# A change to a kernel

A Trainium2 kernel in raw Bass. Each change is traced through the code before it is run; then its result is given, and at the end why.

## The inputs

The reference program's inputs, by name, type and shape:

~~~text
x: float32 [8, 256, 1024]
condB_coeff: float32 [8]
itok_B_2_6: int32 [8]
mask_Bx4096x4096_ik1: int32 [8, 1024, 1024]
L0_cond_W: float32 [1024, 1024]
L0_cond_b: float32 [1024]
L1_cond_W_gate: float32 [2752, 1024]
L1_cond_W_up: float32 [2752, 1024]
L1_cond_W_down: float32 [1024, 2752]
L1_cond_A_gate: float32 [1, 16, 16, 1024]
L1_cond_B_gate: float32 [1, 16, 2752, 16]
L1_cond_A_up: float32 [1, 16, 16, 1024]
L1_cond_B_up: float32 [1, 16, 2752, 16]
L1_cond_A_down: float32 [1, 16, 16, 2752]
L1_cond_B_down: float32 [1, 16, 1024, 16]
~~~

## The kernel

This version passes the check below. Parts that the changes do not touch are left out, as marked.

~~~python
from contextlib import ExitStack
import numpy as np
import concourse.bass as bass
from concourse import mybir
P = 128
B, S, H, F, ADAPTERS, RANK = 8, 256, 1024, 2752, 16, 16
LORA_SCALE = 0.5
BLOCKS, HALVES = 2, 2
N = HALVES * S
HT = H // P
KQ = HT // 2
FT = -(-F // P)
# ... lines 13 to 21 left out
DR = 2 * RANK
S_RING, M_RING, W_RING, S_BANKS = 4, 5, 3, 6
# ... lines 24 to 44 left out
EARLY = [(name, k) for name in ("b11", "b21") for k in range(KQ)]
T4_ORDER = (2, 3, 0, 1)
LATER = [(name, k) for name in ("b12", "b22", "t1", "t2") for k in range(KQ)]
LATER += [("t4", 2), ("t4", 3)] + [("t3", k) for k in range(KQ)] + [("t4", 0), ("t4", 1)]
MADE = [(name, k) for k in range(KQ) for name in ("t3", "t2", "t1")] + [("t4", k) for k in T4_ORDER]
# ... lines 50 to 52 left out
TILE_OF = {"b11": (0, 0), "b21": (KQ, 0), "b12": (0, 1), "b22": (KQ, 1), "t2": (0, 0), "t4": (KQ, 0)}
# ... lines 54 to 80 left out
def pe_order():
    order = [("s", m) for m in range(2 * len(first_stage_order()))]
    for s in range(BLOCKS):
        order += [("h", s, 0, o) for o in range(KQ)]
        for o in range(KQ, HT):
            order += [("h", s, 0, o)] + [("ta", s, 0, 2 * (o - KQ) + i) for i in range(2)]
        for o in range(HT):
            if o == KQ + 1:
# ... lines 89 to 106 left out
class Plan:
    def __init__(self):
# ... lines 109 to 112 left out
        for key in order:
            if key[0] == "h" and key[2:] == (0, 0):
                for u in PLAIN:
                    self.items.append(("g", key[1], 0, u))
                    self.done[self.items[-1]] = self.done["h", key[1], 1, KQ - 1 if u in PLAIN[:2] else HT - 1]
# ... lines 118 to 128 left out
    def place_items(self):
        self.slot, self.slot_free = {}, {}
        cell_user, last = {}, -1
        for key in self.items:
            cells = self.next_cells(last, key[0] != "d", D_RING)
            last = cells[-1]
            self.slot[key] = cells[0] // len(cells)
# ... lines 136 to 178 left out
def build(nc, x, mask, coeff, w0, bias, wgu, wgu_half, wd, wd_left, a_gu, a_down, b_gu, b_down, idx, ident, own,
# ... lines 180 to 184 left out
    at, done, slot_of, entry = plan.index, plan.done, plan.slot, plan.entry
# ... lines 186 to 190 left out
    with ExitStack() as ctx:
        def sb(stack, name, shape, dt):
            return stack.enter_context(nc.sbuf_tensor(name, shape, dt))
        def sem(name):
            return ctx.enter_context(nc.semaphore(name))
        def sems(name, n):
            return [sem(f"{name}{i}") for i in range(n)]
# ... lines 198 to 200 left out
        ident_sb = sb(ctx, "ident_sb", [P, P], f32)
        bias_sb = sb(ctx, "bias_sb", [P, HT], f32)
        coeff_sb = sb(ctx, "coeff_sb", [P, B], f32)
        coeff2 = sb(ctx, "coeff2", [P, B], f32)
        ncoeff = sb(ctx, "ncoeff", [P, B], f32)
# ... lines 206 to 209 left out
        with ExitStack() as first:
            xs = [sb(first, f"xs{s}", [P, HT * 2, 2 * N], f32r) for s in range(BLOCKS)]
            m_raw = sb(first, "m_raw", [P, M_RING, H], f32)
            m_hi = sb(first, "m_hi", [P, S_RING, H], f32r)
            m_lo = sb(first, "m_lo", [P, S_RING, H], f32r)
            w_in = sb(first, "w_in", [P, W_RING, H], f32)
# ... lines 216 to 220 left out
        m_raw_i = m_raw[:, :, :].bitcast(i32)
        with ExitStack() as ring:
# ... lines 223 to 225 left out
            with ExitStack() as gate:
                op_b = sb(gate, "op_b", [P, 7 * KQ * 2, N], f32r)
# ... lines 228 to 246 left out
                with ExitStack() as early:
                    a_in = sb(early, "a_in", [P, 8, H // P * RANK], f32)
# ... lines 249 to 260 left out
        def wide(t, slot):
            return t[:, 2 * slot:2 * slot + 2, :].rearrange("p a n -> p (a n)")
        def slot_ap(t, key):
            if key[0] == "d":
                return t[:, slot_of[key], :]
            return wide(t, slot_of[key])
        def raw_ap(g, name):
            if g[0] == "g":
                return wide(raw, entry[g, name])
            return raw[:, entry[g, name], :]
        def op_at(name, k, low):
            return (OPERANDS.index("t4" if name == "b12" else name) * KQ + k) * 2 + low
        def opd_at(seg, name, kp, low):
            return ((((seg + 1) % 2) * 7 + OPERAND_AT.index(name)) * SEGK + kp) * 2 + low
        def opd_sem(seg, name, kp):
            return (seg % 2 * 7 + STORED[name]) * SEGK + kp
        def opd_turn(s, seg):
            return s * ((SEGS + 1 - seg % 2) // 2) + seg // 2 + 1
        pe_done = sem("pe_done")
        coeff_in, ident_in, late_in, idx_in = sem("coeff_in"), sem("ident_in"), sem("late_in"), sem("idx_in")
        coeffs_ready = sem("coeffs_ready")
        x0_loaded, x_loaded = sems("x0_loaded", 2 * HT), sems("x_loaded", XIN_RING)
# ... lines 283 to 288 stand in the diff
        fx_loaded = dict(zip([*range(11), 15, "e0", "e1"], x0_loaded))
        form_t, form_h, form_l = sem("form_t"), sem("form_h"), sem("form_l")
        raw_loaded = sems("raw_loaded", D_RAW)
        s_made, hi_ready, lo_ready = sem("s_made"), sem("hi_ready"), sem("lo_ready")
        a_loaded, ad_loaded, b_loaded = sem("a_loaded"), sem("ad_loaded"), sems("b_loaded", 2)
        lw_h, lw_l = sem("lw_h"), sem("lw_l")
        bw_h, bw_l = sem("bw_h"), sem("bw_l")
        ta_low, ta_sum, ta_own, t_hi = (sem(n) for n in ("ta_low", "ta_sum", "ta_own", "t_hi"))
        t_ready, t_neg_ready, t_moved = sem("t_ready"), sem("t_neg_ready"), sem("t_moved")
        copied, c_made, silu_made, a_made = sem("copied"), sem("c_made"), sem("silu_made"), sem("a_made")
        tm, ot_h, ot_l = sem("tm"), sem("ot_h"), sem("ot_l")
        ot_stored = sems("ot_stored", OT_RING)
        a21_h, a21_l = sem("a21_h"), sem("a21_l")
        td_low, td_sum, td_pick, td_hi, td_ready = (sem(n) for n in ("td_low", "td_sum", "td_pick", "td_hi", "td_ready"))
        opd_loaded = sems("opd_loaded", 28)
# ... lines 304 to 309 stand in the diff
                return base + {"c11": 1, "c12": 2}[name]
            return base + {"c12": 1, "c22": 2}[name]
        def copy_count(s, f, name):
            return s * ((PAIRS - 1) * 3 + 1) + 3 * (f - 1) + {"p1": 1, "p5": 2, "p6": 3}[name]
        def silu_count(s, f, half):
            return s * (PAIRS * 2 + 2) + 2 * f + (1 + half if f in (0, PAIRS) else 2 - half)
        a_count = silu_count
        def d_count(s, seg, hp, u):
            return ((s * SEGS + seg) * HP + hp) * len(ADDED) + ADDED.index(u) + 1
        def left_count(s, hp):
            return s * HP + hp + 1
        def bd_turn(s, hp):
            return s * (HP // 2) + hp // 2 + 1
        ot_index, ot_slot, ot_before, ot_turn = {}, {}, {}, {}
        stored, slot_user = [0] * OT_RING, {}
        for s in range(BLOCKS):
            names = [(s, kp, n) for kp in range(KP) for n in (KP_ENTRIES if kp else FIRST_KP_ENTRIES)] + [(s, KP, "b12"), (s, KP, "b11")]
            for i, e in enumerate(names):
                slot = (i + 1) % OT_RING
                ot_index[e], ot_slot[e], ot_before[e] = len(ot_index), slot, slot_user.get(slot)
                slot_user[slot] = e
                ot_turn[e] = stored[slot]
                stored[slot] += e[1] < KP and e[2] != "b12"
# ... lines 333 to 368 left out
        def lw_use(key):
            s = key[1]
            return s * (HALVES * KQ + FT) + (key[2] * KQ + key[3] // 2 if key[0] == "ta" else HALVES * KQ + key[2])
# ... lines 372 to 383 left out
        last_s = done["s", len(chunks) - 1]
        first_half_end = len(chunks) // 2 - 1
        def last_down(s):
            return done["d", s, SEGS - 1, HP - 1, PRODUCTS[-1]]
        def last_left(s):
            return done["l", s, HT - 1]
        def last_user_of_form(s):
            return last_s if s == 0 else last_down(s - 1)
        steps_after = first_tile_steps()
        block = ctx.enter_context(nc.Block())
        @block.sync
        def _(sp):
            def x_dma(j):
                s, h, k = j // (2 * HT), j // HT % 2, j % HT
                if j < 2 * HT:
                    sp.dma_start(x_first[:, j, :], x[s, h, k, :, :]).then_inc(x0_loaded[j], 16)
                    return
                n = j - 2 * HT
                if n >= XIN_RING:
                    sp.wait_ge(xl_ready, j - XIN_RING + 1)
                sp.dma_start(x_in[:, n % XIN_RING, :], x[s, h, k, :, :]).then_inc(x_loaded[n % XIN_RING], 16)
# ... lines 405 to 415 stand in the diff
                    sp.wait_ge(lo_ready, plan.entry_after[g, name])
                quad = {"a11": 0, "a21": 1, "a22": 2, "a12": 3}.get(name)
                if g[0] == "l":
                    src = wd_left[g[2], :, :]
                elif g[0] == "d":
                    src = wd[g[2], g[3], quad, :, :]
                elif g[2] == PAIRS:
                    src = wgu_half[int(name == "a12"), :, :]
                else:
                    src = wgu[g[2], quad, :, :]
                sp.dma_start(raw_ap(g, name), src).then_inc(raw_loaded[plan.load_turn[g, name][0]], 16)
            def x1_dma(cell, name, k, s):
                o, h = TILE_OF[name]
                sp.dma_start(fx_ap(cell), x1_d[s, o + k, h, :, :]).then_inc(fx_loaded[cell], 16)
            def early_dma(s, i):
                if i >= 2:
                    sp.wait_ge(form_l, form_count(s, *EARLY[i - 2]))
                elif s:
                    sp.wait_ge(pe_done, last_left(s - 1))
                else:
                    for q in range(X1_RING):
                        sp.wait_ge(x1_stored[q], 16 * x1_store_counts(0)[q])
                x1_dma(f"e{i % 2}", *EARLY[i], s)
            def later_dma(s, name, k):
                cell = STAGED[name, k]
                if name == "t4":
                    sp.wait_ge(form_l, form_count(s, *(EARLY[6 + k] if k < 2 else ("t1", k))))
                elif s and cell in CELL_ROW:
# ... lines 444 to 453 stand in the diff
                x_dma(j)
            sp.dma_start(bias_sb[:, :], bias).then_inc(late_in, 16)
            sp.dma_start(own_sb[:, :], own).then_inc(late_in, 16)
            sp.dma_start(pick[:, :], pick_rows).then_inc(late_in, 16)
            w_dma(1)
            mask_dma(2)
            mask_dma(3)
            x_dma(HT)
            w_dma(2)
            mask_dma(4)
            x_dma(HT + 1)
            for m in range(M_RING, len(chunks)):
                if m % 2 == 0 and m // 2 >= W_RING:
                    w_dma(m // 2)
                mask_dma(m)
                if m % 2 == 0 and HT + 2 <= HT + (m - 4) // 2 < 4 * HT:
                    x_dma(HT + (m - 4) // 2)
                if m - 5 in EARLY_AT_CHUNK:
                    early_dma(0, EARLY_AT_CHUNK[m - 5])
            for m in range(len(chunks), len(chunks) + 5):
                if m - 5 in EARLY_AT_CHUNK:
                    early_dma(0, EARLY_AT_CHUNK[m - 5])
            sp.wait_ge(pe_done, done["s", first_half_end])
            for s in range(BLOCKS):
# ... lines 478 to 482 left out
                for i in range(X1_RING):
                    sp.wait_ge(x1_stored[i], 16 * x1_store_counts(s)[i])
                sp.wait_ge(pe_done, last_left(s - 1) if s else last_s)
                for name in ("b12", "b22", "t2"):
                    for k in range(KQ):
# ... lines 488 to 490 left out
                for k in range(KQ):
# ... lines 492 to 506 left out
        def _(pool):
            def store_entry(e):
                pool.wait_ge(ot_l, ot_index[e] + 1)
                s, kp, name = e
                slot = ot_slot[e]
                pool.dma_start(ops_d[s, kp, STORED[name], :, :], ot[:, 2 * slot:2 * slot + 2, :].rearrange("p a n -> p (a n)")
                               ).then_inc(ot_stored[slot], 16)
# ... lines 514 to 518 left out
            def load_b_gu(adapter, c):
                tile = b_in[c % 2][:, :, :].rearrange("p (x g) n -> p x g n", g=2)
                cols = slice(2 * P * c, 2 * P * (c + 1))
                for q in range(3):
                    for b in range(4):
                        half, row = b // 2, b % 2
                        src = b_gu[ds(adapter[b], 1), :, :, cols].rearrange("a r g n -> (a r) g n")
                        at_row = [slice(q * R2 + i * RANK, q * R2 + (i + 1) * RANK) for i in (row, half)]
# ... lines 527 to 529 left out
                        for g, slot in enumerate((half, row)):
                            pool.dma_start(tile[at_row[g], slot, g, :], src[:, g, :]).then_inc(b_loaded[c % 2], 16)
            def t_rows(half, q, b, cols):
                r = q * R2 + b * RANK
                return t_up[half][r:r + RANK, cols * S:(cols + 1) * S]
# ... lines 535 to 620 left out
                    load_operand(s, 1, u)
                load_b_down(adapter, s, 0)
                for u in PRODUCTS[3:]:
                    load_operand(s, 1, u)
                load_b_down(adapter, s, 1)
                for seg in range(2, SEGS):
                    for u in PRODUCTS:
                        pool.wait_ge(pe_done, done["d", s, seg - 2, HP - 1, u])
                        load_operand(s, seg, u)
                        if seg == 2 and u in ("p6", "p7"):
                            load_b_down(adapter, s, 2 + int(u == "p7"))
                    if seg > 2 or s == BLOCKS - 1:
                        continue
                    adapter = adapters(s + 1)
                    pool.wait_ge(lo_ready, at["l", s, HT - 1] + 1)
                    pool.wait_ge(bw_l, (s + 1) * FT)
                    load_a_gu(adapter)
                    load_b_gu(adapter, 0)
                    pool.wait_ge(td_ready, 2 * HALVES * (s + 1))
                    load_a_down(adapter)
        @block.scalar
# ... lines 642 to 658 stand in the diff
                    act.wait_ge(x0_loaded[j], 16)
                    src = x_first[:, j, :]
                else:
                    n = j - 2 * HT
                    if n == 0:
                        act.wait_ge(xl_ready, 2 * HT)
                    act.wait_ge(x_loaded[n % XIN_RING], 16 * (n // XIN_RING + 1))
                    src = x_in[:, n % XIN_RING, :]
                copy(xs[s][:, 2 * k, h * N:(h + 1) * N], src).then_inc(xh_ready, 1)
            def finish_x1(q):
                s, o, h = tiles1[q]
                act.wait_ge(pe_done, done["s", 2 * q + 1])
                if q >= X1_RING:
                    act.wait_ge(x1_stored[q % X1_RING], 16 * (q // X1_RING))
                nc.scalar.activation(x1_out[:, q % X1_RING, :], ps[q % S_BANKS][:, :], ACT.Identity, bias=bias_sb[:, o:o + 1]
                                     ).then_inc(x1_made, 1)
            def form_hi(s, name, k):
                if name in ("t1", "t2", "t3", "t4"):
                    act.wait_ge(form_t, made_count(s, name, k))
                    if name == "t4":
                        act.wait_ge(pe_done, done["ta", s, 1, k])
# ... lines 680 to 688 left out
                copy(op_b[:, op_at(name, k, 0), :], form_src(name, k)).then_inc(form_h, 1)
            def lora_a(key):
# ... lines 691 to 693 left out
                if key[0] == "ta":
# ... lines 695 to 698 left out
                    copy(dst, src).then_inc(lw_h, 1)
                else:
# ... lines 701 to 704 left out
                    copy(dst[:, :, 0, :], src)
                    copy(dst[:, :, 1, :], src).then_inc(lw_h, 1)
            def lora_b(s, f):
# ... lines 708 to 713 left out
                copy((b_w if f else b_first)[:, :, :], b_in[c % 2][:, :, f % 2 * P:(f % 2 + 1) * P]).then_inc(bw_h, 1)
            def prep(key):
                if plan.slot_free[key]:
                    act.wait_ge(pe_done, plan.slot_free[key])
                if key[0] == "l":
                    _, s, h = key
                    hp, cols = h // 2, slice(h % 2 * P, (h % 2 + 1) * P)
                    act.wait_ge(bd_loaded[hp % 2], 16 * 8 * bd_turn(s, hp))
                    tile = wide(lo, slot_of[key]).rearrange("p (b n) -> p b n", n=P)
                    copy(tile[TR:P, :, :], bd_in[TR:P, hp % 2, :, cols])
                    cell, turn = plan.load_turn[plan.group(key), "a"]
                    act.wait_ge(raw_loaded[cell], 16 * turn)
                    copy(wide(hi, slot_of[key])[:, 0:2 * P], raw_ap(plan.group(key), "a")).then_inc(hi_ready, 1)
# ... lines 727 to 737 left out
                copy(slot_ap(hi, key), src).then_inc(hi_ready, 1)
            def operand_hi(e, src):
# ... lines 740 to 747 left out
                copy(ot[:, 2 * ot_slot[e], :], src).then_inc(ot_h, 1)
            def t_gu_sum(s, half):
# ... lines 750 to 755 left out
                copy(u2[0:2 * R2, :], ps[6 + half][2 * R2:4 * R2, :]).then_inc(ta_low, 1)
            def t_gu_own(s, half):
                act.wait_ge(ta_sum, 2 * s + half + 1)
                for b in range(2):
                    cols = slice(b * S, (b + 1) * S)
                    nc.scalar.activation(u2[0:2 * R2, cols], g2[0:2 * R2, cols], ACT.Copy, scale=own_sb[:, b:b + 1]
                                         ).then_inc(ta_own, 1)
            def t_gu_high(s, half):
                act.wait_ge(ta_own, 2 * (2 * s + half + 1))
                for dst, r in ((t_gate[half], 0), (t_up[half], R2)):
                    copy(dst[0:R2, :], u2[r:r + R2, :])
                    copy(dst[R2:2 * R2, :], u2[r:r + R2, :]).then_inc(t_hi, 1)
            def t_gu_neg(s):
                act.wait_ge(pe_done, done["r", s, 1])
                act.wait_ge(t_ready, 4 * s + 4)
                nc.scalar.activation(t_neg[:, :], t_up[1][:, :], ACT.Copy, scale=-1.0).then_inc(t_neg_ready, 1)
            def first_result(s, half):
# ... lines 773 to 777 left out
                act.wait_ge(form_l, form_count(s, *(("t3", KQ - 1) if half else ("t1", 1))))
# ... lines 779 to 783 left out
            def store(s, hp, u):
                row, half = {"p3": (0, 1), "p7": (1, 1), "p2": (0, 0), "p4": (1, 0)}[u]
                h, cols = 2 * hp + row, slice(half * N, (half + 1) * N)
                act.wait_ge(d_added, d_count(s, SEGS - 1, hp, u))
                act.dma_start(out[s, h, :, cols], acc[:, h, cols]).then_inc(out_stored[h], 16)
            def seed_down(key):
# ... lines 790 to 799 left out
                copy(ps[3 * (g % 2) + 2][:, :], ps[3 * (g % 2)][:, :]).then_inc(d_seeded, 1)
            def t_down_low(s, half):
# ... lines 802 to 805 left out
                for b in range(2):
                    r, cols = 2 * DR * b, slice(b * S, (b + 1) * S)
                    nc.scalar.activation(td_w[r:r + DR, 0, cols], ps[6 + half][r + DR:r + 2 * DR, cols], ACT.Copy,
                                         scale=LORA_SCALE).then_inc(td_low, 1)
            def t_down_hi(s, half):
                act.wait_ge(td_sum, 2 * (HALVES * s + half + 1))
                copy(td_h[:, :], td_w[0:DR, 1, :]).then_inc(td_hi, 1)
            def evict(key):
                _, s, f, u = key
                act.wait_ge(pe_done, done[key])
                if u == "p1" or u == "q1":
# ... lines 817 to 820 left out
                    copy(p1c[:, :] if u == "q1" else ps[3 * (f % 2) + 2][:, :], ps[3 * (f % 2)][:, :]).then_inc(copied, 1)
# ... lines 822 to 829 left out
                elif u == "p5":
                    if f > 1:
                        act.wait_ge(c_made, c_count(s, f - 1, "c22"))
                    else:
                        act.wait_ge(form_l, form_count(s, "t4", KQ - 1))
                    copy(p5c[:, :], ps[3 * (f % 2) + 1][:, :]).then_inc(copied, 1)
                    lora_a(("td", s, f - 1))
                elif u == "p6":
                    copy(u2c[:, :], ps[3 * (f % 2)][:, :]).then_inc(copied, 1)
# ... lines 839 to 846 left out
                elif u == "p2":
                    act.wait_ge(a_made, a_count(s, f - 1, 0))
                    nc.scalar.activation(g1[:, :], ps[3 * (f % 2) + 2][:, :], ACT.Silu).then_inc(silu_made, 1)
                    act.wait_ge(a_made, a_count(s, f, 1))
                    operand_hi((s, f // 2, ("b12", "b22")[f % 2]), odd_or_even(f))
                if u == "p4":
                    act.wait_ge(a_made, a_count(s, f, 0))
                    operand_hi((s, f // 2, ("b11", "b21")[f % 2]), a32[:, 0, :])
                    lora_b(s, f + 1)
                if u in ("q2", "q4"):
                    half = int(u == "q4")
                    gate, silu = ((g1, u2), (g2, p5c))[half]
                    act.wait_ge(c_made, c_count(s, f, ("c11", "c12")[half]))
                    nc.scalar.activation(silu[HALF:P, :], gate[0:HALF, :], ACT.Silu).then_inc(silu_made, 1)
                    if u == "q2":
                        half_tile_hi(s, 0)
                        lora_a(("td", s, PAIRS))
            def half_tile_hi(s, half):
                act.wait_ge(a_made, a_count(s, PAIRS, half))
                cols = slice(half * N, (half + 1) * N)
                copy(act21[0:HALF, cols], a32[0:HALF, 0, :])
# ... lines 868 to 880 stand in the diff
                sign(m)
            for m in (2, 3):
                matrix_hi(m)
            sign(4)
            act.wait_ge(late_in, 16 * 3)
            for m in range(len(chunks)):
                if m % 2:
                    finish_x1(m // 2)
                if m + 5 < len(chunks):
                    sign(m + 5)
                if m + 4 < len(chunks):
                    matrix_hi(m + 4)
                if m % 2 == 0 and m // 2 < 3 * HT:
                    x_hi(HT + m // 2)
                if m in EARLY_AT_CHUNK:
                    form_hi(0, *EARLY[EARLY_AT_CHUNK[m]])
                if m == len(chunks) - 3:
                    for key in plan.items[:G_RING]:
                        prep(key)
            ready = G_RING
            for key in plan.events:
# ... lines 902 to 929 left out
                    form_hi(key[1] + 1, *EARLY[EARLY_AT_DOWN[key[3:]]])
                if key[0] == "d" and key[2] == 0 and key[3:] in T_DOWN_AT:
                    step, *args = T_DOWN_AT[key[3:]]
                    if step == "low":
                        t_down_low(key[1], *args)
                    elif step == "hi":
                        t_down_hi(key[1], *args)
                if key[0] == "d" and key[2] == SEGS - 1:
                    late = {"p1": ("p2", 1), "p5": ("p4", 1), "p7": ("p3", 0), "p4": ("p7", 0)}.get(key[4])
                    if late and key[3] >= late[1]:
                        store(key[1], key[3] - late[1], late[0])
                    if key[3:] == (HP - 1, "p4"):
                        store(key[1], HP - 1, "p2")
                        store(key[1], HP - 1, "p4")
            for h in range(HT):
                act.wait_ge(out_stored[h], 32 * BLOCKS)
        @block.vector
        def _(dve):
            def sub(o, a, b):
                return nc.vector.tensor_tensor(o, a, b, ALU.subtract)
            def add(o, a, b):
# ... lines 951 to 969 stand in the diff
                src = x_first[:, j, :] if s == 0 else x_in[:, (j - 2 * HT) % XIN_RING, :]
                cols = slice(h * N, (h + 1) * N)
                sub(xs[s][:, 2 * k + 1, cols], src, xs[s][:, 2 * k, cols]).then_inc(xl_ready, 1)
            def form_make(s, name, k):
                out = fx_ap(later_cell(name, k))
                t2_ap = fx_ap(later_cell("t2", k))
                if name == "t3":
                    dve.wait_ge(form_l, form_count(s, "b22", k))
                    end = sub(out, fx_ap(STAGED["b22", k]), out)
                elif name == "t2":
                    dve.wait_ge(fx_loaded[STAGED["t2", k]], 16 * fx_turn[s, "later", "t2", k])
                    dve.wait_ge(form_t, made_count(s, "t3", k))
                    end = add(out, fx_ap(later_cell("t3", k)), out)
                else:
                    if name == "t4":
                        dve.wait_ge(fx_loaded[STAGED["t4", k]], 16 * fx_turn[s, "later", "t4", k])
                    dve.wait_ge(form_t, made_count(s, "t2", k))
                    end = sub(out, out, t2_ap)
                end.then_inc(form_t, 1)
            def form_lo(s, name, k):
                dve.wait_ge(form_h, form_count(s, name, k))
                sub(op_b[:, op_at(name, k, 1), :], form_src(name, k), op_b[:, op_at(name, k, 0), :]).then_inc(form_l, 1)
            def lora_a(key):
                r = lw_slot(key)
                dve.wait_ge(lw_h, lw_use(key) + 1)
                if key[0] == "ta":
# ... lines 996 to 998 left out
                    sub(tile[:, :, 1, :, :], src, tile[:, :, 0, :, :]).then_inc(lw_l, 1)
                else:
# ... lines 1001 to 1003 left out
                    sub(tile[:, :, 2, :], src, tile[:, :, 0, :])
                    sub(tile[:, :, 3, :], src, tile[:, :, 1, :]).then_inc(lw_l, 1)
            def lora_b(s, f):
                dve.wait_ge(bw_h, s * FT + f + 1)
                q, tile = slice(R2, 2 * R2), b_w if f else b_first
                sub(tile[q, :, :], b_in[f // 2 % 2][q, :, f % 2 * P:(f % 2 + 1) * P], tile[q, :, :]).then_inc(bw_l, 1)
# ... lines 1010 to 1013 left out
            def make_first(g):
# ... lines 1015 to 1017 left out
                if first == "sum":
                    add(raw_ap(g, "sum"), raw_in(g, "a11"), raw_in(g, "a12")).then_inc(s_made, 1)
# ... lines 1020 to 1022 left out
                add(raw_ap(g, "s1"), raw_in(g, "a21"), raw_in(g, "a22")).then_inc(s_made, 1)
                sub(raw_ap(g, "a21"), raw_in(g, "a11"), raw_ap(g, "a21")).then_inc(s_made, 1)
            def make_second(g):
                dve.wait_ge(s_made, plan.made[g, "s3"])
                dve.wait_ge(lo_ready, at[(*g, "p1")] + 1)
                sub(raw_ap(g, "a11"), raw_ap(g, "s1"), raw_ap(g, "a11")).then_inc(s_made, 1)
# ... lines 1029 to 1031 left out
                sub(raw_ap(g, "s4"), raw_in(g, "a12"), raw_ap(g, "a11")).then_inc(s_made, 1)
            def prep(key):
                g, n = plan.group(key), at[key]
                if key[0] == "l":
# ... lines 1036 to 1039 left out
                    for b in range(4):
                        sub(tile[0:HALF, b, :], src[0:HALF, P:2 * P], high[0:HALF, P:2 * P])
                    cols = slice(h % 2 * P, (h % 2 + 1) * P)
                    sub(tile[HALF:TR, :, :], bd_in[TR:P, h // 2 % 2, :, cols], tile[TR:P, :, :])
                    sub(high[:, 2 * P:3 * P], src[:, 0:P], high[:, 0:P]).then_inc(lo_ready, 1)
                else:
# ... lines 1046 to 1052 left out
                    sub(slot_ap(lo, key), src, slot_ap(hi, key)).then_inc(lo_ready, 1)
                if n + 1 < len(plan.items) and plan.items[n + 1][-1] in ("p1", "q1") and key[-1] != PLAIN[-1]:
                    make_first(plan.group(plan.items[n + 1]))
            def operand_lo(e, src):
                dve.wait_ge(ot_h, ot_index[e] + 1)
                slot = 2 * ot_slot[e]
                sub(ot[:, slot + 1, :], src, ot[:, slot, :]).then_inc(ot_l, 1)
            def t_gu_sum(s, half):
# ... lines 1061 to 1065 left out
                add(g2[0:2 * R2, :], ps[6 + half][0:2 * R2, :], u2[0:2 * R2, :]).then_inc(ta_sum, 1)
            def t_gu_low(s, half):
                m = 2 * s + half
                for i, (dst, r) in enumerate(((t_gate[half], 0), (t_up[half], R2))):
                    dve.wait_ge(t_hi, 2 * m + i + 1)
                    sub(dst[2 * R2:3 * R2, :], u2[r:r + R2, :], dst[r:r + R2, :]).then_inc(t_ready, 1)
            def first_result(s, half):
                if half:
                    dve.wait_ge(form_l, form_count(s, "t3", KQ - 1))
# ... lines 1075 to 1078 left out
                if half:
                    dve.wait_ge(a_made, a_count(s, 0, 1))
                    sub(t_sum[:, :], a32[:, 1, :], a32[:, 0, :]).then_inc(tm, 1)
                    operand_lo((s, 0, "t1"), t_sum[:, :])
            def t_down_sum(s, half, b):
                n = HALVES * s + half
                dve.wait_ge(td_low, 2 * (n + 1))
                r, cols = 2 * DR * b, slice(b * S, (b + 1) * S)
                nc.vector.scalar_tensor_tensor(
                    out=td_w[0:DR, 1, cols], in0=ps[6 + half][r:r + DR, cols], scalar=LORA_SCALE,
                    in1=td_w[r:r + DR, 0, cols], op0=ALU.mult, op1=ALU.add).then_inc(td_sum, 1)
# ... lines 1090 to 1094 left out
            def t_down_ready(s, half, i):
# ... lines 1096 to 1099 left out
                nc.vector.scalar_tensor_tensor(
                    out=act_t[r:r + DR, half * N:(half + 1) * N], in0=td_h[:, :], scalar=pick[:, 1:2],
                    in1=td_w[0:DR, 0, :], op0=ALU.mult, op1=ALU.add).then_inc(td_ready, 1)
            def evict(key):
# ... lines 1104 to 1115 left out
                elif u == "p3":
                    if f == 2:
                        dve.wait_ge(t_moved, 16 * 12 * (s + 1))
                        sub(t_neg[:, :], t_up[0][:, :], t_up[1][:, :]).then_inc(t_neg_ready, 1)
# ... lines 1120 to 1122 left out
                    add(g2[:, :], u2c[:, :], y_ps[:, :]).then_inc(c_made, 1)
                elif u == "p7":
                    dve.wait_ge(pe_done, done[key])
                    dve.wait_ge(copied, copy_count(s, f, "p5"))
                    add(u2[:, :], x_ps[:, :], p5c[:, :]).then_inc(c_made, 1)
# ... lines 1128 to 1137 left out
                if u == "p4":
# ... lines 1139 to 1147 left out
                    if f % 2:
                        dve.wait_ge(ot_l, ot_index[s, kp, "b21"] + 1)
                        sub(a32[:, 1, :], a_odd[:, :], a32[:, 1, :]).then_inc(tm, 1)
                        sub(t_sum[:, :], a_odd[:, :], t_sum[:, :]).then_inc(tm, 1)
                        dve.wait_ge(tm, tm_count(s, kp, "t2"))
                        sub(a32[:, 0, :], a32[:, 0, :], t_sum[:, :]).then_inc(tm, 1)
                    elif f < PAIRS - 1:
                        sub(t_sum[:, :], a32[:, 1, :], a32[:, 0, :]).then_inc(tm, 1)
                    lora_b(s, f + 1)
                if u in ("q2", "q4"):
# ... lines 1158 to 1161 left out
                    add(gate[:, :], first[:, :], second[:, :]).then_inc(c_made, 1)
# ... lines 1163 to 1171 left out
            def half_tile_lo(s, half):
                dve.wait_ge(a_made, a_count(s, PAIRS, half))
                dve.wait_ge(a21_h, HALVES * s + half + 1)
                cols = slice(half * N, (half + 1) * N)
                sub(act21[HALF:P, cols], a32[0:HALF, 0, :], act21[0:HALF, cols]).then_inc(a21_l, 1)
            def add_down(key):
                _, s, seg, hp, u = key
                g = (s * SEGS + seg) * HP + hp
                x_ps, y_ps, z_ps = ps[3 * (g % 2)], ps[3 * (g % 2) + 1], ps[3 * (g % 2) + 2]
                bank = {"p5": y_ps, "p3": y_ps, "p2": z_ps}.get(u, x_ps)
                row, half = {"p5": (1, 1), "p6": (0, 1), "p3": (0, 1), "p7": (1, 1), "p2": (0, 0),
                             "p4": (1, 0)}[u]
                if seg == 0 and u in ("p5", "p6"):
                    dve.wait_ge(acc_loaded[2 * hp + row], 16 * (s + 1))
                dve.wait_ge(pe_done, done["l", s, 2 * hp] if (seg, u) == (LEFT_SEG, "p3") else done[key])
                if d_count(s, seg, hp, u) > 1:
                    dve.wait_ge(d_added, d_count(s, seg, hp, u) - 1)
                if (seg, u) == (LEFT_SEG + 1, "p5"):
                    dve.wait_ge(left_added, left_count(s, hp))
                dst = acc[:, 2 * hp + row, half * N:(half + 1) * N]
                add(dst, dst, bank[:, :]).then_inc(d_added, 1)
            def add_left(s, hp):
                dve.wait_ge(pe_done, done["l", s, 2 * hp + 1])
                dve.wait_ge(d_added, d_count(s, LEFT_SEG, hp, "p7"))
                dst = acc[:, 2 * hp + 1, N:2 * N]
                add(dst, dst, ps[6 + hp % 2][:, :]).then_inc(left_added, 1)
# ... lines 1198 to 1211 stand in the diff
                form_matrix(m)
            for m in (2, 3):
                matrix_lo(m)
            form_matrix(4)
            dve.wait_ge(late_in, 16 * 3)
            for m in range(len(chunks)):
                if m + 5 < len(chunks):
                    form_matrix(m + 5)
                if m + 4 < len(chunks):
                    matrix_lo(m + 4)
                if m % 2 == 0 and m // 2 < 3 * HT:
                    x_lo(HT + m // 2)
                if m in EARLY_AT_CHUNK:
                    form_lo(0, *EARLY[EARLY_AT_CHUNK[m]])
                if m == len(chunks) - 3:
                    for key in plan.items[:G_RING]:
                        prep(key)
            ready = G_RING
            for key in plan.events:
                if key[0] == "g":
# ... lines 1232 to 1264 left out
                    elif kind == "result":
                        first_result(s, *args)
                if key[0] == "d" and key[2] == SEGS - 1 and key[1] < BLOCKS - 1 and key[3:] in EARLY_AT_DOWN:
                    form_lo(key[1] + 1, *EARLY[EARLY_AT_DOWN[key[3:]]])
                if key[0] == "d" and key[2] == 0 and key[3:] in T_DOWN_AT:
                    step, *args = T_DOWN_AT[key[3:]]
                    if step == "sum":
                        t_down_sum(key[1], *args)
                    elif step == "hi":
                        t_down_pick(key[1], *args)
                    elif step == "ready":
                        t_down_ready(key[1], *args)
        @block.tensor
        def _(pe):
            mm = nc.tensor.matmul
            def mm_new(dst, weight, v, start=False, stop=False):
                return mm(dst, weight, v, start=start, stop=stop)
            def mm_on(dst, weight, v, start=False, stop=False):
                return mm(dst, weight, v, start=False, stop=stop, skip_group_check=True)
            def stage0(m):
                s, o, b = chunks[m]
# ... lines 1286 to 1295 stand in the diff
                    mm_to(dst, m_hi[:, slot, w], xs[s][:, 2 * k, cols], start=k == 0 and m % 2 == 0)
                    mm_to(dst, m_hi[:, slot, w], xs[s][:, 2 * k + 1, cols])
                    end = mm_to(dst, m_lo[:, slot, w], xs[s][:, 2 * k, cols], stop=k == HT - 1)
                end.then_inc(pe_done, 1)
            def first_part(s, half, o):
                k, name = o % KQ, (("b11", "b12"), ("b21", "b22"))[o // KQ][half]
                if o == 0 and half == 0 and s:
                    pe.wait_ge(d_added, d_count(s - 1, SEGS - 1, HP - 1, "p2"))
                elif o == 0 and half == 0:
                    pe.wait_ge(x1_made, len(tiles1) - 2)
                elif o == 0 and s == 0:
                    pe.wait_ge(x1_made, len(tiles1))
                pe.wait_ge(form_l, form_count(s, name, k))
                w, i = slice(k * P, (k + 1) * P), op_at(name, k, 0)
                for row in range(2):
                    key = ("g", s, 0, PLAIN[2 * (o // KQ) + row])
                    if half == 0:
                        pe.wait_ge(lo_ready, at[key] + 1)
                    dst, high, low = first_bank(row, half), slot_ap(hi, key), slot_ap(lo, key)
                    mm_new(dst[:, :], high[:, w], op_b[:, i, :], start=o == 0)
                    mm_new(dst[:, :], high[:, w], op_b[:, i + 1, :])
# ... lines 1317 to 1324 left out
            def gate_up(s, f, u):
# ... lines 1326 to 1365 left out
                for k in range(KQ):
                    if f == 1:
                        pe.wait_ge(form_l, form_count(s, name, k))
                    w, i = slice(k * P, (k + 1) * P), op_at(name, k, 0)
                    mm_to(dst[:, :], high[:, w], op_b[:, i, :], start=first and k == 0)
                    mm_to(dst[:, :], high[:, w], op_b[:, i + 1, :])
                    if k == KQ - 1 and loras:
# ... lines 1373 to 1382 left out
                    end = mm_to(dst[:, :], low[:, w], op_b[:, i, :], stop=k == KQ - 1)
                end.then_inc(pe_done, 1)
            def a_gate_up(s, half, o):
# ... lines 1386 to 1389 left out
                i = op_at((("b11", "b12"), ("b21", "b22"))[o // KQ][half], o % KQ, 0)
                mm(ps[6 + half][:, :], lw_ap(key, half), op_b[:, i, :], start=o == 0, stop=False)
                mm(ps[6 + half][:, :], lw_ap(key, half), op_b[:, i + 1, :], start=False, stop=o == HT - 1).then_inc(pe_done, 1)
            def a_down_act(s, f):
# ... lines 1394 to 1406 left out
                for half, name in enumerate((top, low)):
                    slot = 2 * ot_slot[s, f // 2, name]
                    for i in (slot, slot + 1):
                        end = mm(ps[6 + half][:, :], lw_ap(key, half), ot[:, i, :], start=f == 0 and i == slot,
                                 stop=False)
                end.then_inc(pe_done, 1)
            def down(s, seg, hp, u):
# ... lines 1414 to 1437 left out
                for kp in range(SEGK):
                    if hp == 0:
                        pe.wait_ge(opd_loaded[opd_sem(seg, name, kp)], 16 * opd_turn(s, seg))
                    w, i = slice(kp * P, (kp + 1) * P), opd_at(seg, name, kp, 0)
# ... lines 1442 to 1445 left out
            def left(s, h):
# ... lines 1447 to 1453 left out
                for half, dst in ((1, ps[6 + hp % 2] if h % 2 else y_ps), (0, x_ps if h % 2 else z_ps)):
# ... lines 1455 to 1466 left out
                    for b in range(2):
                        cols, v = slice(half * N + b * S, half * N + (b + 1) * S), 2 * half + b
                        end = mm_to(dst[:, b * S:(b + 1) * S], low[:, v * P:(v + 1) * P], act_t[:, cols], stop=b == 1)
# ... lines 1470 to 1472 left out
def kernel(x, condB_coeff, itok_B_2_6, mask_Bx4096x4096_ik1, L0_cond_W, L0_cond_b, L1_cond_W_gate, L1_cond_W_up,
# ... lines 1474 to 1477 left out
    def pad_f(a, axis, before=0):
# ... lines 1479 to 1483 left out
    x, mask = np.asarray(x), np.asarray(mask_Bx4096x4096_ik1)
    w_gate, w_up, w_down = (np.asarray(w) for w in (L1_cond_W_gate, L1_cond_W_up, L1_cond_W_down))
    gate, up = (w[:PAIRS * P].reshape(PAIRS, P, 2, KQ, P).transpose(2, 0, 4, 3, 1).reshape(2, PAIRS, P, KQ * P)
                for w in (w_gate, w_up))
    tail = np.concatenate([w[PAIRS * P:] for w in (w_gate, w_up)]).reshape(P, 2, KQ, P)
# ... lines 1489 to 1498 left out
    arrays = {
        "x": x.reshape(BLOCKS, HALVES, N, HT, P).transpose(0, 1, 3, 4, 2),
        "mask": mask.reshape(B, HT, P, HT, P).transpose(0, 3, 2, 1, 4).reshape(B, HT, P, H),
        "coeff": np.broadcast_to(np.asarray(condB_coeff), (P, B)),
        "w0": np.asarray(L0_cond_W).reshape(HT, P, HT, P).transpose(0, 3, 2, 1).reshape(HT, P, H),
        "bias": np.asarray(L0_cond_b).reshape(HT, P).T,
        "wgu": np.stack([gate[0], up[0], up[1], gate[1]], 1),
        "wgu_half": tail.transpose(1, 3, 2, 0).reshape(2, P, KQ * P),
# ... lines 1507 to 1522 left out
    return got.transpose(0, 3, 1, 2).reshape(B, S, H)
~~~

## The check

Each version is built for the chip and then run in the instruction-level simulator with its race detector on. The run must end, and the outputs must be finite and agree with the reference within bounds. A version can fail by a data race, a semaphore race, a deadlock, NaN or inf, wrong values, a read of memory that it has not written, or a refusal by the build. The simulator fills memory that was never written with NaN and refuses most reads of bytes that still belong to an earlier tile. The race detector takes semaphore waits and drains, with what follows from them, as order. Queue order serves between TensorE's matmuls and transposes, except in the row-tile case below; on another engine it does not order a compute instruction's write after an earlier compute instruction's read, whatever the distance. It also counts as data races, when nothing orders them, two engines on one PSUM bank and 32-partition quadrant, reads included; two matmuls from different row tiles of one tiling mode into one bank and quadrant; and two Pool instructions in which different Q7 cores both read or both write the same 16 partitions, the cores being counted from each operand's start partition. A wait on an engine's compute instruction covers its earlier compute instructions. Most reads of SBUF or PSUM bytes last written under another tensor's name are refused, padding included.

## Change 1, to the kernel above

~~~diff
--- before.py
+++ after.py
@@ -283,6 +283,7 @@
         xh_ready, xl_ready = sem("xh_ready"), sem("xl_ready")
         w_loaded, w_ident = sems("w_loaded", W_RING), sem("w_ident")
         m_loaded = sems("m_loaded", M_RING)
+        mask_half_in, w_half_in = sem("mask_half_in"), sem("w_half_in")
         sign_ready, m_ready, m_hi_ready, m_lo_ready = sem("sign_ready"), sem("m_ready"), sem("m_hi_ready"), sem("m_lo_ready")
         x1_made = sem("x1_made")
         x1_stored = sems("x1_stored", X1_RING)
@@ -304,6 +305,10 @@
         acc_loaded, bd_loaded = sems("acc_loaded", HT), sems("bd_loaded", 2)
         d_added, left_added, out_stored = sem("d_added"), sem("left_added"), sems("out_stored", HT)
         d_seeded = sem("d_seeded")
+        def matrix_cols(m, part):
+            return slice(0, H) if m else slice(part * (H // 2), (part + 1) * (H // 2))
+        def matrix_count(m, part=0):
+            return m + 2 if m else part + 1
         def c_count(s, f, name):
             base = s * PAIRS * 2 + 2 * (f - 1)
             if f == PAIRS:
@@ -405,11 +410,15 @@
             def mask_dma(m):
                 s, o, b = chunks[m]
                 if m >= M_RING:
-                    sp.wait_ge(m_lo_ready, m - M_RING + 1)
+                    sp.wait_ge(m_lo_ready, matrix_count(m - M_RING))
                 sp.dma_start(m_raw_i[:, m % M_RING, :], mask[4 * s + b, o, :, :]).then_inc(m_loaded[m % M_RING], 16)
+            def first_matrix_dma(part):
+                cols = matrix_cols(0, part)
+                sp.dma_start(m_raw_i[:, 0, cols], mask[0, 0, :, cols]).then_inc(m_loaded[0] if part else mask_half_in, 16)
+                sp.dma_start(w_in[:, 0, cols], w0[0, :, cols]).then_inc(w_loaded[0] if part else w_half_in, 16)
             def w_dma(q):
                 if q >= W_RING:
-                    sp.wait_ge(m_ready, 2 * (q - W_RING) + 2)
+                    sp.wait_ge(m_ready, matrix_count(2 * (q - W_RING) + 1))
                 sp.dma_start(w_in[:, q % W_RING, :], w0[tiles1[q][1], :, :]).then_inc(w_loaded[q % W_RING], 16)
             def weight_dma(g, name):
                 if plan.entry_after[g, name]:
@@ -444,10 +453,12 @@
                     sp.wait_ge(out_stored[CELL_ROW[cell]], 32 * s)
                 x1_dma(cell, name, k, s)
             sp.dma_start(coeff_sb[:, :], coeff).then_inc(coeff_in, 16)
-            mask_dma(0)
-            w_dma(0)
+            x_dma(0)
             sp.dma_start(ident_sb[:, :], ident).then_inc(ident_in, 16)
-            for j in range(4):
+            first_matrix_dma(0)
+            x_dma(1)
+            first_matrix_dma(1)
+            for j in range(2, 4):
                 x_dma(j)
             mask_dma(1)
             for j in range(4, HT):
@@ -642,17 +653,21 @@
         def _(act):
             def copy(o, i):
                 return nc.scalar.activation(o, i, ACT.Copy)
-            def sign(m):
+            def sign(m, part=0):
                 s, o, b = chunks[m]
-                act.wait_ge(m_loaded[m % M_RING], 16 * (m // M_RING + 1))
-                nc.scalar.activation(m_raw[:, m % M_RING, :], m_raw_i[:, m % M_RING, :], ACT.Identity,
-                                     bias=ncoeff[:, 4 * s + b:4 * s + b + 1], scale=coeff2[:, 4 * s + b:4 * s + b + 1]
-                                     ).then_inc(sign_ready, 1)
-            def matrix_hi(m):
-                act.wait_ge(m_ready, m + 1)
+                if (m, part) == (0, 0):
+                    act.wait_ge(mask_half_in, 16)
+                else:
+                    act.wait_ge(m_loaded[m % M_RING], 16 * (m // M_RING + 1))
+                tile, tile_i = m_raw[:, m % M_RING, matrix_cols(m, part)], m_raw_i[:, m % M_RING, matrix_cols(m, part)]
+                nc.scalar.activation(tile, tile_i, ACT.Identity, bias=ncoeff[:, 4 * s + b:4 * s + b + 1],
+                                     scale=coeff2[:, 4 * s + b:4 * s + b + 1]).then_inc(sign_ready, 1)
+            def matrix_hi(m, part=0):
+                act.wait_ge(m_ready, matrix_count(m, part))
                 if m >= S_RING:
                     act.wait_ge(pe_done, done["s", m - S_RING])
-                copy(m_hi[:, m % S_RING, :], m_raw[:, m % M_RING, :]).then_inc(m_hi_ready, 1)
+                cols = matrix_cols(m, part)
+                copy(m_hi[:, m % S_RING, cols], m_raw[:, m % M_RING, cols]).then_inc(m_hi_ready, 1)
             def x_hi(j):
                 s, h, k = j // (2 * HT), j // HT % 2, j % HT
                 if s == 0:
@@ -868,13 +883,16 @@
                 copy(act_t[0:HALF, cols], a32[0:HALF, 0, :]).then_inc(a21_h, 1)
             act.wait_ge(coeffs_ready, 1)
             nc.scalar.activation(silu_warm[:, :], coeff_sb[:, 0:1], ACT.Silu)
-            sign(0)
-            for k in range(HT):
+            for part in range(2):
+                x_hi(part)
+                sign(0, part)
+                if part:
+                    x_hi(2)
+                matrix_hi(0, part)
+            for k in range(3, HT):
                 if k == HT // 2:
                     sign(1)
                 x_hi(k)
-                if k == 0:
-                    matrix_hi(0)
                 if k == HT // 2 + 1:
                     matrix_hi(1)
             for m in (2, 3):
@@ -951,19 +969,24 @@
                 return nc.vector.tensor_tensor(o, a, b, ALU.add)
             def mult(o, a, b):
                 return nc.vector.tensor_tensor(o, a, b, ALU.mult)
-            def form_matrix(m):
+            def form_matrix(m, part=0):
                 s, o, b = chunks[m]
-                q, slot = m // 2, m // 2 % W_RING
+                q, slot, cols = m // 2, m // 2 % W_RING, matrix_cols(m, part)
                 if m % 2 == 0:
-                    dve.wait_ge(w_loaded[slot], 16 * (q // W_RING + 1))
-                    tile = w_in[:, slot, o * P:(o + 1) * P]
-                    add(tile, tile, ident_sb[:, :]).then_inc(w_ident, 1)
-                    dve.wait_ge(w_ident, q + 1)
-                dve.wait_ge(sign_ready, m + 1)
-                add(m_raw[:, m % M_RING, :], m_raw[:, m % M_RING, :], w_in[:, slot, :]).then_inc(m_ready, 1)
-            def matrix_lo(m):
-                dve.wait_ge(m_hi_ready, m + 1)
-                sub(m_lo[:, m % S_RING, :], m_raw[:, m % M_RING, :], m_hi[:, m % S_RING, :]).then_inc(m_lo_ready, 1)
+                    if (m, part) == (0, 0):
+                        dve.wait_ge(w_half_in, 16)
+                    else:
+                        dve.wait_ge(w_loaded[slot], 16 * (q // W_RING + 1))
+                    if part == 0:
+                        tile = w_in[:, slot, o * P:(o + 1) * P]
+                        add(tile, tile, ident_sb[:, :]).then_inc(w_ident, 1)
+                        dve.wait_ge(w_ident, q + 1)
+                dve.wait_ge(sign_ready, matrix_count(m, part))
+                add(m_raw[:, m % M_RING, cols], m_raw[:, m % M_RING, cols], w_in[:, slot, cols]).then_inc(m_ready, 1)
+            def matrix_lo(m, part=0):
+                dve.wait_ge(m_hi_ready, matrix_count(m, part))
+                cols = matrix_cols(m, part)
+                sub(m_lo[:, m % S_RING, cols], m_raw[:, m % M_RING, cols], m_hi[:, m % S_RING, cols]).then_inc(m_lo_ready, 1)
             def x_lo(j):
                 s, h, k = j // (2 * HT), j // HT % 2, j % HT
                 dve.wait_ge(xh_ready, j + 1)
@@ -1198,14 +1221,18 @@
             dve.wait_ge(coeff_in, 16)
             nc.vector.tensor_scalar(coeff2[:, :], coeff_sb[:, :], 2.0, None, ALU.mult)
             nc.vector.tensor_scalar(ncoeff[:, :], coeff_sb[:, :], -1.0, None, ALU.mult).then_inc(coeffs_ready, 1)
-            dve.wait_ge(ident_in, 16)
-            form_matrix(0)
-            for k in range(HT):
+            for part in range(2):
+                x_lo(part)
+                if part == 0:
+                    dve.wait_ge(ident_in, 16)
+                form_matrix(0, part)
+                if part:
+                    x_lo(2)
+                matrix_lo(0, part)
+            for k in range(3, HT):
                 if k == HT // 2:
                     form_matrix(1)
                 x_lo(k)
-                if k == 0:
-                    matrix_lo(0)
                 if k == HT // 2 + 1:
                     matrix_lo(1)
             for m in (2, 3):
@@ -1286,10 +1313,12 @@
                 q, slot = m // 2, m % S_RING
                 if m % 2 == 0 and q >= S_BANKS:
                     pe.wait_ge(x1_made, q - S_BANKS + 1)
-                pe.wait_ge(m_lo_ready, m + 1)
+                pe.wait_ge(m_lo_ready, matrix_count(m))
                 mm_to = mm_on if m % 2 else mm_new
                 cols, dst = slice(b * S, (b + 1) * S), ps[q % S_BANKS][:, m % 2 * S:(m % 2 + 1) * S]
                 for k in range(HT):
+                    if m == 0 and k == KQ:
+                        pe.wait_ge(m_lo_ready, matrix_count(0, 1))
                     if o == 0 and b % 2 == 0:
                         pe.wait_ge(xl_ready, 2 * HT * s + HT * (b // 2) + k + 1)
                     w = slice(k * P, (k + 1) * P)
~~~

### Trace

1. The diff, hunk by hunk.
   - Two semaphores are added, `mask_half_in` and `w_half_in`.
   - `matrix_cols(m, part)` gives all 1024 columns for m>0 and a 512-column half for m=0. `matrix_count(m, part=0)` gives m+2 for m>0 and part+1 for m=0.
   - SP: the ring waits in `mask_dma` and `w_dma` use `matrix_count`. `first_matrix_dma(part)` loads half of `m_raw` slot 0 and half of `w_in` slot 0.
   - SP start order: coeff, x 0, ident, half 0, x 1, half 1, x 2 and 3, mask 1.
   - ACT: `sign` and `matrix_hi` take a part, and the prologue is interleaved with `x_hi(0..2)`.
   - DVE: `form_matrix` and `matrix_lo` take a part, and the prologue is interleaved with `x_lo(0..2)`.
   - PE: `stage0` waits `matrix_count(m)`, plus a second wait at m=0, k=KQ.

2. Counts of the shared semaphores. Matrix 0 now adds two increments to each of `sign_ready`, `m_ready`, `m_hi_ready` and `m_lo_ready`. After matrix 0 the value is 2, after matrix 1 it is 3, after matrix m it is m+2. For m>0 `matrix_count(m)` = m+2 is therefore the full count. For m=0 the default gives `matrix_count(0)` = 1, which means the left half only; 2 needs `part=1`. Every call whose argument can be 0 with no part deserves a look.

3. PE. `stage0(0)` waits `m_lo_ready` ≥ 1, then uses `w = slice(k*P, (k+1)*P)` for k=0..3, columns 0–511, which are the left half. At k = KQ = 4 it waits for `matrix_count(0, 1)` = 2 before columns 512–1023. For m=1 the wait is 3. `m_lo` part 0 follows `m_hi` part 0 through `m_hi_ready` ≥ 1, so `m_hi` is covered too.

4. `w_dma`. For q=3 the wait is `matrix_count(2*0+1)` = 3, so `form_matrix(1)`, the last reader of `w_in` slot 0, has finished. For q=4 it is `matrix_count(3)` = 5, matrix 3. The argument is always odd and never 0, so this ring is sound. `w_loaded[0]` gets 16 from the right half and 16 more from q=3; `form_matrix(6)` waits 32. The left half has its own `w_half_in`.

5. Does the prologue deadlock? ACT: x_hi(0), sign(0,0), matrix_hi(0,0) which needs `m_ready` ≥ 1, x_hi(1), sign(0,1), x_hi(2), matrix_hi(0,1) which needs 2. DVE: x_lo(0), ident wait, form(0,0) giving `m_ready` 1, matrix_lo(0,0) which needs `m_hi_ready` 1, x_lo(1), form(0,1) which needs `sign_ready` 2, x_lo(2), matrix_lo(0,1). Each wait between ACT and DVE is fed by an earlier step of the other engine. `x_lo(j)` waits `xh_ready` ≥ j+1, and the x order 0,1,2,3… is kept on both engines. No cycle.

6. The identity add for m=0 runs once, at part 0, on `w_in` columns `o*P:(o+1)*P`. The DMA hardcodes `mask[0, 0]` and `w0[0]`, so it takes chunk 0 as tile o=0; `chunks` is left out. With o=0 the add touches columns 0–127, inside the loaded left half.

7. `mask_dma` for m ≥ M_RING = 5. At m=5 the slot is 5 % 5 = 0 and the wait is `sp.wait_ge(m_lo_ready, matrix_count(m - M_RING))` = `matrix_count(0)` = 1. The DMA then writes `m_raw_i[:, 0, :]`, all 1024 columns. Value 1 is the increment of `matrix_lo(0, 0)`, the left half. At m=6 the wait is `matrix_count(1)` = 3, which is right. So the question is whether something else orders mask 5 after the right half's users.

8. Users of slot 0, columns 512–1023: the right-half mask DMA; `sign(0,1)` reading and writing in place; `form_matrix(0,1)` reading and writing; `matrix_hi(0,1)` reading; `matrix_lo(0,1)` reading. On DVE `matrix_lo(0,0)` comes before x_lo(1), form(0,1), x_lo(2) and matrix_lo(0,1). On ACT sign(0,1) and matrix_hi(0,1) come after matrix_hi(0,0). A wait met by `m_lo_ready` = 1 covers none of them.

9. Could SP have an earlier wait that closes it? Before mask 5, SP issues coeff, x, ident, halves, masks 1–4, `w_dma(1)`, `w_dma(2)`, bias, own, pick, `x_dma(8)` and `x_dma(9)`. `x_dma` with j < 16 has no wait, `mask_dma(1..4)` has none because m < 5, and `w_dma(1..2)` has none because q < 3. In the loop, m=5 is odd, so `w_dma` is skipped. The wait for 1 is the only one. Before the change it covered the whole of matrix 0; now it covers half.

10. So mask 5's write to columns 512–1023 is unordered with the right half's reads and writes on ACT and DVE. It is unordered even with the right-half load: the Trainium skill's DMA page says two DMAs through one engine are not ordered by their queue, and SP has observed nothing that follows from `m_loaded[0]`.

11. A companion fault: the right-half load and mask 5 both increment `m_loaded[0]`, and sign(0,1) waits 16 on it. Mask 5's increment is not ordered after that wait, so mixed increments could meet it. The same DMA page warns of two DMAs in flight sharing one semaphore. This comes from the same missing half count. Mask 5's data writes precede its completion increments, so the memory conflict is the earlier event.

12. Values on a likely schedule: mask 5 needs DMA time behind many queued loads, so the right half may well be consumed in time and the numbers stay right. That does not help under a detector that, for this DMA against ACT and DVE, counts only waits and drains and what follows from them.

13. Weighing. PE, `w_dma`, the prologue order and the other counts hold. The certain fault is `mask_dma(5)` waiting 1 where 2 is needed, giving an unordered DMA overwrite of the right half of `m_raw` slot 0. The semaphore race on `m_loaded[0]` is the second candidate, reached with the same DMA. The forecast is a data race.

Verdict before the run: it fails with a data race (chance of passing: 4 in 100).

### Result

The version failed with a data race.

~~~text
RaceCondition: Single-core race (core 0)
WRITE(m_raw) without proper synchronization with prior op READ(m_raw) which is DVE instruction #10, but this WRITE is only synchronized with DVE instructions through #6. The current op is SDMA packets on HWDGE queue of SP (qSPDynamicHW) engines 0,1,2,3,4,5,6,7,8,9,10,11,12,13,14,15 (#25 on engine 0).
Prior Instruction I-7264 : DVE TensorTensor wait:S[m_hi_ready]>=2 out=[dt.float32r@m_lo_set+512:[[4096, 128], [1, 512]]] in=[dt.float32@m_raw_set+512:[[5120, 128], [1, 512]], dt.float32r@m_hi_set+512:[[4096, 128], [1, 512]]] op=AluOpType.subtract  update:S[m_lo_ready]++1
Current Instruction I-78 :  SP DMACopy wait:S[m_lo_ready]>=1 out=[dt.int32@m_raw_set:[[5120, 128], [1, 1024]]] in=[dt.int32@in_mask_set+1310720:[[1024, 128], [1, 1024]]] queue=qSPDynamicHW mode=Copy oob_is_err=True cce_op=AluOpType.bypass single_packet=False ant_dge_precooked=True  update:S[m_loaded0]+=16
~~~

## Trying a fix

Steps 7 to 9 found this fault: DMACopy I-78 is mask 5, let through by `m_lo_ready` >= 1, while DVE instruction #10 is `matrix_lo(0, 1)`, reading `m_raw` columns 512 to 1023. The repair must ask `mask_dma` for count 2 at m = 5, as `matrix_count(0, 1)` gives.

~~~diff
--- before.py
+++ after.py
@@ -411,5 +411,5 @@
                 s, o, b = chunks[m]
                 if m >= M_RING:
-                    sp.wait_ge(m_lo_ready, matrix_count(m - M_RING))
+                    sp.wait_ge(m_lo_ready, matrix_count(m - M_RING, 1))
                 sp.dma_start(m_raw_i[:, m % M_RING, :], mask[4 * s + b, o, :, :]).then_inc(m_loaded[m % M_RING], 16)
             def first_matrix_dma(part):
~~~

Mask 5 now waits for 2, the right half's `matrix_lo`, behind which stand both halves' loads, signs, additions and copies. Its increment of `m_loaded[0]` is then also ordered after ACT's wait for 16. For m > 5 the part is ignored and the count stays m - 3. Neither half needs mask 5, so no cycle arises. The remaining risk is a fault elsewhere in the halved prologue, such as an unprinted use of a shifted count. Chance of passing: 90 in 100.

The patched version passed the check.

The run confirms that asking for count 2 is enough for the check; the patched version was not run on a chip. The patch cures the fault: only m = 5 changes its wait, and `matrix_lo(0, 1)` is the last reader that mask 5 must follow. It gives up no part of the change. A second wait for 2 in `mask_dma` when m is 5 would do as well.

## Why change 1 failed

The message shows the rule that decides the case: a write has to be ordered after an earlier read of the same bytes, and between this DMA and the Vector engine only what follows from SP's waits gives that order. Before the change matrix 0 added a single increment, so count 1 meant the whole matrix and protected the slot. A chip could be harmed: the Trainium skill's DMA page places the wait on the issuing sequencer before dispatch, so nothing else holds this DMA back. No run shows actual corruption.

The trace in hindsight. The forecast was right. Step 7 decided it, and step 9 closed the escape, since no other wait precedes that DMA on SP. Step 6 rested on left-out `chunks`; the message's source offset 1310720 = 10 × 131072 is mask entry [1, 2], which fits o=2 for m=5 and makes o=0 likely for m=0, and the patched version passed. Step 12's timing was a guess and no run measured it. Step 11's second fault, `sign(0, 1)`'s wait on `m_loaded[0]` against mask 5's increment, was not reported. The patched version lacks it: there mask 5 is issued only after that wait has been met.

To carry over. When one tile's work is split so that it increments a shared semaphore twice, recompute every wait on that semaphore, those for later tiles included, and above all the ring's refill wait, and check what a default argument returns there.
